# A change to a kernel

A Trainium2 kernel in raw Bass. Each change is traced through the code before it is run; then its result is given, and at the end why.

## The inputs

From the reference program:

~~~python
kernel_name = 'mk_prb_d1_jaxref_r4_bb6ff9'
~~~

The reference program's inputs, by name, type and shape:

~~~text
L0_attn_x: float32 [8, 512, 256]
L0_attn_Wq: float32 [256, 256]
L0_attn_bq: float32 [256]
L0_attn_Wk: float32 [256, 256]
L0_attn_bk: float32 [256]
L0_attn_Wv: float32 [256, 256]
L0_attn_bv: float32 [256]
L0_attn_Wo: float32 [256, 256]
L0_attn_bo: float32 [256]
L0_attn_Aq: float32 [8, 256]
L0_attn_Bq: float32 [256, 8]
L0_attn_Av: float32 [8, 256]
L0_attn_Bv: float32 [256, 8]
L0_ffn_router_w: float32 [256, 8]
L0_ffn_router_b: float32 [8]
L0_ffn_we_gate: float32 [8, 256, 256]
L0_ffn_we_up: float32 [8, 256, 256]
L0_ffn_we_down: float32 [8, 256, 256]
~~~

## The kernel

This version passes the check below. Parts that the changes do not touch are left out, as marked.

~~~python
from contextlib import ExitStack
import concourse.bass as bass
from concourse import mybir
P = 128
ALU = mybir.AluOpType
ACT = mybir.ActivationFunctionType
X = mybir.AxisListType.X
F32 = mybir.dt.float32
F32R = mybir.dt.float32r
I32 = mybir.dt.int32
U32 = mybir.dt.uint32
B, T, C = 8, 512, 256
H, D, R = 16, 16, 8
E = 8
NTOK = B * T
TT = T // P
CC = C // P
G = 4
HG = H // G
UNITS = B * G
NS = HG * TT
STEPS = 2 * TT
EPS = 1e-5
LORA_SCALE = 4.0
ZROW = 96
KROWS = 98
REG_TILES = NTOK // P + 1
REG = REG_TILES * P
SLOT_TILES = 2 * NTOK // P + E
SPARE_TILES = E
ROWS = E * REG + SPARE_TILES * P
C_ID, C_TRI, C_ONE = 0, P, 2 * P
C_IOTA = 3 * P
C_BASE = C_IOTA + TT * E
C_THR = C_BASE + TT * E
C_LOW = C_THR + E * 32
C_P = C_LOW + E * E
C_PAD = C_P + 1
C_END = C_PAD + E
PLAN = {
# ... lines 41 to 45 left out
EPI = ["OT", "NT0", "NT1", "WO0", "WO1", "WO2", "WO3"]
LAST_BATCH = {"NT0", "NT1", "WO0", "WO1", "WO2", "WO3"}
KINDS = {"first": 0, "mid": 1, "last": B - 1}
def uses(kind, g, i):
    out = []
    for name in PLAN.get((g, i), []):
        if kind == "first" and (name in LAST_BATCH or (name == "OT" and g == 0)):
            continue
        if kind == "last" and name == "MT" and g == G - 1:
            continue
        out.append(name)
    return out
def listed(kind):
    return [(g, n) for g in range(G) for i in range(STEPS) for n in uses(kind, g, i)]
N_FIRST, N_MID, N_LAST = len(listed("first")), len(listed("mid")), len(listed("last"))
def misc_before(b, kind, g, name):
    if kind == "start":
        return 0
    if kind == "first":
        return 1 + listed("first").index((g, name))
    if kind == "mid":
        return (b - 1) * N_MID + (1 + N_FIRST + listed("mid").index((g, name)))
    before_last = 1 + N_FIRST + (B - 2) * N_MID
    if kind == "last":
        return before_last + listed("last").index((g, name))
    return before_last + N_LAST + EPI.index(name)
def lora_attention_moe(nc, x, wqT, wkT, wvT, woT, bq, bk, bv, bo, aq, bqT, av, bvT, rw, rb, wg, wu, wd, cst, out):
    qk_scr = nc.dram_tensor("qk_scr", [2, H, 2, D, NTOK], F32).ap()
    v_scr = nc.dram_tensor("v_scr", [NTOK, C], F32).ap()
    xg_scr = nc.dram_tensor("xg_scr", [ROWS, C], F32).ap()
    yg_scr = nc.dram_tensor("yg_scr", [SLOT_TILES * P, C], F32).ap()
    tab_scr = nc.dram_tensor("tab_scr", [P, 2], I32).ap()
    ctx = ExitStack()
    with ctx:
        def sb(name, shape, dt=F32):
            return ctx.enter_context(nc.sbuf_tensor(name, shape, dt))
        def sem(name):
            return ctx.enter_context(nc.semaphore(name))
        def sems(*names):
            return [sem(n) for n in names]
# ... lines 86 to 97 left out
        wd_hi = sb("wd_hi", [P, E, CC, C], F32R)
# ... lines 99 to 115 left out
        both = sb("both", [P, TT, E])
        before = sb("before", [P, TT, E])
# ... lines 118 to 136 left out
        low = sb("low", [P, E, E])
        ends = sb("ends", [P, E])
        past = sb("past", [P, E])
        pastn = sb("pastn", [P, E])
        t_e, t_s, t_o = (sb(n, [P, 1]) for n in ("t_e", "t_s", "t_o"))
        tab_f = sb("tab_f", [P, 2])
        tab_i = sb("tab_i", [P, 2], I32)
        tab_row = sb("tab_row", [1, 2 * P], I32)
        pad_f = sb("pad_f", [P, E])
        pad_i = sb("pad_i", [P, E], I32)
        zero_rows = sb("zero_rows", [P, C])
        stack = sb("stack", [P, G, 2, HG * T], F32R)
        v_st = sb("v_st", [P, TT, C])
        v_aug = sb("v_aug", [P, G, TT, HG, 32])
        with nc.sbuf_tensor("wd_lo", [P, E, CC, C], F32R) as wd_lo:
            pass
        probs = sb("probs", [P, 2, HG * T])
        wgu_lo = stack[:, 2:4, :, :].rearrange("p g a n -> p (g a n)").rearrange("p (e k n) -> p e k n", e=E, k=CC)
        staged = v_aug[:, :, :, :, :].rearrange("p g t h d -> p (g t h d)")
        staged_gu = staged[:, 0:CC * 2 * C].rearrange("p (k n) -> p k n", k=CC)
        staged_d = staged[:, CC * 2 * C:CC * 3 * C].rearrange("p (k n) -> p k n", k=CC)
        nmax = sb("nmax", [P, 2, NS])
        nmax_hi = sb("nmax_hi", [NS, P], F32R)
        nmax_lo = sb("nmax_lo", [NS, P], F32R)
        o_sb = work[:, 0:T]
        on = work[:, T:T + TT * C].rearrange("p (t c) -> p t c", t=TT)
        onT = work[:, T + TT * C:T + TT * C + CC * T].rearrange("p (k n) -> p k n", k=CC)
        res = work[:, 5 * T:5 * T + TT * C].rearrange("p (t c) -> p t c", t=TT)
        yb = work[:, 5 * T + TT * C:5 * T + 3 * TT * C].rearrange("p (k c) -> p k c", k=2 * TT)
        rden = sb("rden", [P, TT, HG, 1])
        pos_g = sb("pos_g", [P, 2 * TT], I32)
        w_g = sb("w_g", [P, 2 * TT])
        def tiles_at(start, n, width):
            return work[:, start:start + n * width].rearrange("p (s c) -> p s c", s=n)
        xg = tiles_at(0, 4, C)
        th, hg, hid = tiles_at(4 * C, 2, C), tiles_at(6 * C, 2, C), tiles_at(8 * C, 2, C)
        yt = tiles_at(10 * C, 2, C)
        xgT = qk_hi[:, :, :].rearrange("p s (l n) -> p s l n", l=2)
        hidT = qk_lo[:, :, :].rearrange("p s (l n) -> p s l n", l=2)
        ident, tri, ones = (consts[:, c:c + P] for c in (C_ID, C_TRI, C_ONE))
        iota_e = consts[:, C_IOTA:C_IOTA + TT * E].rearrange("p (t e) -> p t e", t=TT)
        base_e = consts[:, C_BASE:C_BASE + TT * E].rearrange("p (t e) -> p t e", t=TT)
        s_ps = ctx.enter_context(nc.psum_tensor("s_ps", [P, 4, T], F32))
        st_ps = ctx.enter_context(nc.psum_tensor("st_ps", [P, 2, T], F32))
        o_ps = ctx.enter_context(nc.psum_tensor("o_ps", [P, T], F32))
        misc = ctx.enter_context(nc.psum_tensor("misc", [P, T], F32))
        p_ps, a_xt_ps, v_ps = s_ps[:, 0:2, :], s_ps[:, 2:4, :], st_ps
        rt_ps, rk_ps = o_ps, misc
        prep_ps = [misc, o_ps, p_ps[:, 0, :], p_ps[:, 1, :]]
        gu_ps, dn_ps, xt_ps, ht_ps = s_ps[:, 0:2, :], s_ps[:, 2:4, :], st_ps, [o_ps, misc]
        epi_banks = {"OT": misc, "NT0": s_ps[:, 0, :], "NT1": s_ps[:, 1, :], "WO0": s_ps[:, 2, :], "WO1": s_ps[:, 3, :],
                     "WO2": st_ps[:, 0, :], "WO3": st_ps[:, 1, :]}
        def bank_of(kind, name):
            return epi_banks[name] if kind == "epi" else misc
        w_in, staged_in, whi_done, wlo_done = sems("w_in", "staged_in", "whi_done", "wlo_done")
        settled, bvw, setup = sems("settled", "bvw", "setup")
        prep_full, prep_done = sems("prep_full", "prep_done")
        x_ld = sems("x_ld0", "x_ld1")
        ln_chain, guessed, newton_chain, rstd_done, ln_done = sems("ln_chain", "guessed", "newton_chain", "rstd_done", "ln_done")
        axt_full, xnT_done, qk_full, hi_done, lo_done = sems("axt_full", "xnT_done", "qk_full", "hi_done", "lo_done")
        qk_out = sems("qk_out0", "qk_out1")
        v_full, v_copied, v_out = sems("v_full", "v_copied", "v_out")
        rt_full, logits_done, route_chain, route_ready = sems("rt_full", "logits_done", "route_chain", "route_ready")
        rk_full, row_done, rank_chain, egap_done, pos_ready = sems("rk_full", "row_done", "rank_chain", "egap_done", "pos_ready")
        scattered, ct_full = sems("scattered", "ct_full")
        tab_chain, tab_ready, tab_out, tab_in, rows_ready = sems("tab_chain", "tab_ready", "tab_out", "tab_in", "rows_ready")
        halves_set, zeroed, pad_out, spare_out = sems("halves_set", "zeroed", "pad_out", "spare_out")
        xg_in = [sem(f"xg_in{s}") for s in range(4)]
        y_out = sems("y_out0", "y_out1")
        first_rows_in, rows_in, ones_in, xlo_done, hlo_done = sems("first_rows_in", "rows_in", "ones_in", "xlo_done", "hlo_done")
        xt_full, xgT_done, gu_full, th_done, hg_chain, h_done = sems("xt_full", "xgT_done", "gu_full", "th_done", "hg_chain", "h_done")
        ht_full, hT_done, dn_full, y_done = sems("ht_full", "hT_done", "dn_full", "y_done")
        misc_full, misc_free = sems("misc_full", "misc_free")
        stack_in = [sem(f"stack_in{g}") for g in range(G)]
        max_in = [sem(f"max_in{g}") for g in range(G)]
        s_full, max_done, st_full, exp_done = sems("s_full", "max_done", "st_full", "exp_done")
        av_done, vst_in, vaug_done, osb_ready = sems("av_done", "vst_in", "vaug_done", "osb_ready")
        mt_chain, ot_chain = sems("mt_chain", "ot_chain")
        posg_done, wg_done, yb_in, comb_chain, comb_done = sems("posg_done", "wg_done", "yb_in", "comb_chain", "comb_done")
        res_in, res_out = sems("res_in", "res_out")
        N_W = 15
        LO_SLOTS = (2, 3)
        STACK_DMAS = 5
        SETUPS = 2
        NEWTON = 3
        LN_LINKS, NEWTON_LINKS = TT + 4, 4 * NEWTON
        ROUTE_LINKS, RANK_LINKS = 10, 5
        COMB_LINKS = 3
        TABLE_LINKS = 13
        block = ctx.enter_context(nc.Block())
        def chain(eng, signal, start):
            n = [0]
            def link(ins):
                n[0] += 1
                ins.then_inc(signal, 1)
                eng.wait_ge(signal, start + n[0])
            return link, n
        def settle(eng):
            eng.sem_inc(settled, 1)
        def wait_if(eng, signal, value):
            if not isinstance(value, int) or value > 0:
                eng.wait_ge(signal, value)
        def projections(eng, body):
            body(0, 0, 3)
            with eng.Fori(0, (B - 4) // 2) as i:
                body(2 * i + 1, 1, 3)
                body(2 * i + 2, 0, 3)
            for a in range(B - 3, B):
                body(a, a % 2, min(3, B - 1 - a))
        def zero_pads(eng, experts):
            eng.wait_ge(zeroed, 1)
            eng.wait_ge(tab_ready, 1)
            rows = [eng.value_load(pad_i[0:1, e:e + 1], min_val=e * REG, max_val=e * REG + NTOK) for e in experts]
            for row in rows:
                eng.dma_start(xg_scr[bass.ds(row, P), :], zero_rows[:, :]).then_inc(pad_out, 16)
        def slot_tiles(eng, step):
            for s in (-2, -1, 0, 1):
                step(s, s // 2, s)
            turns = (SLOT_TILES - 4) // 8
            with eng.Fori(0, turns) as i:
                for c in range(2, 10):
                    step(8 * i + c, 4 * i + c // 2, c)
            for s in range(8 * turns + 2, SLOT_TILES + 1):
                step(s, s // 2, s)
        def batches(eng, body):
            body(0, "first")
            with eng.Fori(1, B - 1) as b:
                body(b, "mid")
            body(B - 1, "last")
        def rows_of(dram, a):
            return dram[bass.ds(a * T, T), :].rearrange("(t p) c -> p t c", p=P)
        @block.sync
        def _(sp):
            def load_x(a, s):
                sp.dma_start(x_in[:, s, :, :], rows_of(x, a)).then_inc(x_ld[s], 16)
            def store_qk(a, m):
                sp.wait_ge(lo_done, 4 * a + (m + 1))
                settle(sp)
                for part, src in ((0, qk_hi), (1, qk_lo)):
                    sp.dma_start(qk_scr[m % 2, 8 * (m // 2):8 * (m // 2) + 8, part, :, bass.ds(a * T, T)],
                                 src[:, m % 2, :].bitcast(F32)).then_inc(qk_out[m % 2], 16)
            def load_stack(a, g):
                cols, hs = bass.ds(a * T, T), slice(HG * g, HG * g + HG)
                q_pair = qk_scr[0, hs, :, :, cols].rearrange("h l d n -> (l d) h n")
                k_pair = qk_scr[1, hs, :, :, cols].rearrange("h l d n -> (l d) h n")
                k_hi, k_lo = (qk_scr[1, hs, p, :, cols].rearrange("h d n -> d h n") for p in (0, 1))
                for row, j, src in ((0, 0, q_pair), (32, 0, q_pair), (0, 1, k_pair), (32, 1, k_lo), (48, 1, k_hi)):
                    dst = stack[row:row + src.shape[0], g, j, :].bitcast(F32).rearrange("p (h n) -> p h n", h=HG)
                    sp.dma_start(dst, src).then_inc(stack_in[g], 16)
            def load_max(b, g, freed):
                sp.wait_ge(misc_free, freed)
                for row, src in ((ZROW, nmax_hi), (ZROW + 1, nmax_lo)):
                    sp.dma_start(stack[row:row + 1, g, 0, :].bitcast(F32).rearrange("p (r q) -> p r q", r=NS),
                                 src[:, :].bitcast(F32)).then_inc(max_in[g], 16)
# ... lines 291 to 304 left out
            def expert_weights(e):
                wait_if(sp, wlo_done, e)
                settle(sp)
                for src, dst in ((wg, staged_gu[:, :, 0:C]), (wu, staged_gu[:, :, C:2 * C]), (wd, staged_d)):
                    sp.dma_start(dst, src[bass.ds(e, 1), :, :].rearrange("e (k p) n -> p (e k) n", p=P)).then_inc(staged_in, 16)
            def fixed_rows(g, signal):
                for rows, j in ((slice(64, ZROW), slice(0, 2)), (slice(ZROW, KROWS), slice(1, 2))):
                    sp.dma_start(stack[rows, g, j, :].bitcast(F32), stack[rows, 0, j, :].bitcast(F32)).then_inc(signal, 16)
            def load_table():
                sp.wait_ge(tab_ready, 1)
                sp.dma_start(tab_scr, tab_i[:, :]).then_inc(tab_out, 16)
                zero_pads(sp, range(E // 2))
                sp.wait_ge(tab_out, 16)
                sp.dma_start(tab_row[:, :], tab_scr.rearrange("(o p) c -> o (p c)", o=1)).then_inc(tab_in, 16)
# ... lines 319 to 343 left out
            def load_v(b):
                wait_if(sp, vaug_done, G * b)
                if not isinstance(b, int):
                    settle(sp)
                sp.dma_start(v_st[:, :, :], rows_of(v_scr, b)).then_inc(vst_in, 16)
            def load_xg(s, c):
                n = sp.value_load(tab_row[0:1, bass.ds(2 * s, 1)], min_val=0, max_val=ROWS // P - 1)
                wait_if(sp, xt_full, s - 3)
                sp.dma_start(xg[:, c % 4, :], xg_t[bass.ds(n, 1), :, :].rearrange("o p c -> (o p) c")).then_inc(xg_in[c % 4], 16)
            def expert_step(s, half, c):
                if c == -2:
                    for k in range(3):
                        load_xg(k, k)
                if c + 5 < SLOT_TILES:
                    load_xg(s + 5, c + 5)
                if c == -2:
                    sp.wait_ge(v_out, 16 * B)
                    for q in range(2):
                        sp.wait_ge(qk_out[q], 64 * B)
                    load_max(0, 0, 1)
                    fixed_rows(1, first_rows_in)
                    load_stack(0, 1)
                    load_v(0)
                if c >= 1:
                    sp.wait_ge(y_done, s)
                    sp.dma_start(yg_scr[bass.ds(P * s - P, P), :], yt[:, (c - 1) % 2, :]).then_inc(y_out[(c - 1) % 2], 16)
            slot_tiles(sp, expert_step)
            def load_res(d):
                wait_if(sp, res_out, 16 * d)
                if not isinstance(d, int):
                    settle(sp)
                sp.dma_start(res, rows_of(x, d)).then_inc(res_in, 16)
            def store_out(d, freed):
                sp.wait_ge(misc_free, freed)
                if not isinstance(d, int):
                    settle(sp)
                sp.dma_start(rows_of(out, d), res).then_inc(res_out, 16)
            sp.wait_ge(gu_full, SLOT_TILES)
            for g in LO_SLOTS:
                fixed_rows(g, rows_in)
                load_stack(0, g)
            sp.wait_ge(dn_full, SLOT_TILES)
            for s in range(2):
                sp.wait_ge(y_out[s], 16 * (SLOT_TILES // 2))
            def attention(b, kind):
                if kind != "first":
                    sp.wait_ge(st_full, NS * G * b)
                    settle(sp)
                    load_stack(b, 3)
                else:
                    load_res(0)
                def max_of_next(g):
                    load_max(b if g < 3 else b + 1, (g + 1) % G, misc_before(b, kind, g, "MT") + 1)
                def next_stack(g):
                    sp.wait_ge(st_full, NS * G * b + NS * (g + 1))
                    settle(sp)
                    load_stack(b + 1, g)
                max_of_next(0)
                if kind != "last":
                    load_v(b + 1)
                    next_stack(0)
                max_of_next(1)
                if kind != "last":
                    next_stack(1)
                if kind != "first":
                    store_out(b - 1, misc_before(b, kind, 1, "WO3") + 1)
                max_of_next(2)
                if kind != "last":
                    next_stack(2)
                    if kind != "first":
                        load_res(b)
                    max_of_next(3)
                elif kind != "first":
                    load_res(b)
            batches(sp, attention)
            for t in range(TT):
                sp.wait_ge(misc_free, misc_before(0, "epi", 0, f"WO{t}") + 1)
                sp.dma_start(out[(B - 1) * T + P * t:(B - 1) * T + P * t + P, :], res[:, t, :]).then_inc(res_out, 16)
            sp.wait_ge(res_out, 16 * (B - 1 + TT))
        @block.tensor
        def _(pe):
            pe.wait_ge(w_in, 16 * N_W)
            for k, (lo_a, lo_b) in enumerate(((aq_s, bqT_s), (av_s, bvT_s))):
                for c in range(CC):
                    last = pe.matmul(prep_ps[k][:, C * c:C * c + C], lo_a[:, P * c:P * c + P], lo_b[:, :], start=True, stop=True)
                last.then_inc(prep_full, 1)
            pe.matmul(prep_ps[2][:, 0:E], ones[0:1, :], rb_row[:, :], start=True, stop=True).then_inc(prep_full, 1)
            pe.wait_ge(bvw, 1)
            for k in range(CC):
                pe.matmul(prep_ps[3][:, 0:C], bv_wide[:, k, :], wo_s[:, k, :], start=(k == 0), stop=False)
            pe.matmul(prep_ps[3][:, 0:C], ones[0:1, :], bo_row[:, :], start=False, stop=True).then_inc(prep_full, 1)
            def transpose_x(a, s):
                pe.wait_ge(ln_done, TT * a + TT)
                for k in range(CC):
                    wait_if(pe, xnT_done, 2 * a - 1 + k)
                    for t in range(TT):
                        last = pe.transpose(a_xt_ps[:, k, P * t:P * t + P], xn[:, s, t, P * k:P * k + P], ident)
                    last.then_inc(axt_full, 1)
            def ranks(a):
                pe.wait_ge(route_ready, a + 1)
                wait_if(pe, row_done, a)
                pe.matmul(rk_ps[:, 0:TT * E], tri, both[:, :, :].rearrange("p t e -> p (t e)"), start=True, stop=False)
                pe.matmul(rk_ps[:, 0:TT * E], ones, before[:, :, :].rearrange("p t e -> p (t e)"), start=False, stop=True)\
                    .then_inc(rk_full, 1)
            def project(a, s, more):
# ... lines 449 to 463 left out
                for m in range(4):
# ... lines 465 to 469 left out
                    if m == 1:
                        ranks(a)
                        if more == 0:
                            pe.wait_ge(logits_done, B)
                            pe.matmul(rt_ps[:, 0:E], ones, seen[:, :], start=True, stop=True).then_inc(ct_full, 1)
                    if m == 2 and more:
                        transpose_x(a + 1, 1 - s)
            transpose_x(0, 0)
            pe.wait_ge(prep_done, 4)
            projections(pe, project)
            def use(b, kind, g, name):
                bank = bank_of(kind, name)
                after = {"NT1": "NT0", "WO1": "WO0", "WO2": "WO0", "WO3": "WO0"}.get(name, name) if kind == "epi" else name
                wait_if(pe, misc_free, misc_before(b, kind, g, after))
                if name == "MT":
                    u1, par = (0, 0) if kind == "start" else (G * b + g + 1, (g + 1) % 2)
                    pe.wait_ge(max_done, NS * (u1 + 1))
                    last = pe.transpose(bank[0:NS, 0:P], nmax[:, par, :], ident)
                elif name == "OT":
                    w = UNITS - 1 if kind == "epi" else G * b + g - 1
                    pe.wait_ge(osb_ready, w + 1)
                    for t in range(TT):
                        last = pe.transpose(bank[:, P * t:P * t + P], o_sb[:, P * t:P * t + P], ident)
                elif name in ("NT0", "NT1"):
                    k = int(name[2])
                    for t in range(TT):
                        last = pe.transpose(bank[:, P * t:P * t + P], on[:, t, P * k:P * k + P], ident)
                else:
                    t = int(name[2])
                    for k in range(CC):
                        last = pe.matmul(bank[:, 0:C], onT[:, k, P * t:P * t + P], wo_s[:, k, :], start=(k == 0), stop=(k == CC - 1))
                last.then_inc(misc_full, 1)
            def score(v, g, k):
                j, t = k // TT, k % TT
                wait_if(pe, max_done, NS * v + (k - 3))
                pe.matmul(s_ps[:, k % 4, :], stack[0:ZROW, g, 0, T * j + P * t:T * j + P * t + P],
                          stack[0:ZROW, g, 1, T * j:T * j + T], start=True, stop=True).then_inc(s_full, 1)
            pe.wait_ge(row_done, B)
            pe.wait_ge(lo_done, 4 * B)
            pe.wait_ge(v_copied, 2 * B)
            pe.wait_ge(xnT_done, 2 * B)
            pe.wait_ge(stack_in[0], 16 * STACK_DMAS)
            for k in range(NS):
                score(0, 0, k)
            use(0, "start", 0, "MT")
            pe.wait_ge(wlo_done, E)
            pe.wait_ge(tab_in, 16)
            pe.wait_ge(tab_ready, 1)
            pe.wait_ge(max_done, NS)
            pe.wait_ge(misc_free, 1)
            expert_reg = [pe.alloc_register(f"expert_{k}") for k in range(4)]
            def expert_of(c):
                return pe.snap(expert_reg[c % 4], min_val=0, max_val=E - 1)
            def transpose_tile(s, half, c):
                pe.wait_ge(xg_in[c % 4], tile_loads(s, c))
                wait_if(pe, xlo_done, s - 1)
                for k in range(CC):
                    last = pe.transpose(xt_ps[:, c % 2, P * k:P * k + P], xg[:, c % 4, P * k:P * k + P], ident)
                last.then_inc(xt_full, 1)
            def tile_loads(s, c):
                return 16 * (s // 4 + 1) if isinstance(s, int) else 4 * s + (16 - 4 * (c % 4))
            def load_expert(s, c):
                pe.reg_load(expert_reg[c % 4], tab_row[0:1, bass.ds(2 * s + 1, 1)])
            def product(dst, xT, w_hi, w_lo, e, between=None):
                for k in range(CC):
                    if k == CC - 1 and between:
                        between()
                    for l, w in ((0, w_hi), (0, w_lo), (1, w_hi)):
                        last = pe.matmul(dst, xT[:, l, P * k:P * k + P], w[:, bass.ds(e, 1), k, :].rearrange("p o n -> p (o n)"),
                                         start=(k == 0 and w is w_hi and l == 0), stop=(k == CC - 1 and l == 1))
                return last
            def gate_up(s, c):
                e = expert_of(c)
                pe.wait_ge(xlo_done, s + 1)
                wait_if(pe, h_done, s - 1)
                next_expert = (lambda: load_expert(s + 1, c + 1)) if c + 1 < SLOT_TILES else None
                product(gu_ps[:, c % 2, :], xgT[:, c % 2, :, :], wgu_hi, wgu_lo, e, next_expert).then_inc(gu_full, 1)
            def transpose_hidden(s, c):
                pe.wait_ge(h_done, s + 1)
                wait_if(pe, hlo_done, s - 1)
                for k in range(CC):
                    last = pe.transpose(ht_ps[c % 2][:, P * k:P * k + P], hid[:, c % 2, P * k:P * k + P], ident)
                last.then_inc(ht_full, 1)
            def down(s, c):
                e = expert_of(c)
                pe.wait_ge(hlo_done, s + 1)
                wait_if(pe, y_done, s - 1)
                product(dn_ps[:, c % 2, 0:C], hidT[:, c % 2, :, :], wd_hi, wd_lo, e).then_inc(dn_full, 1)
            def expert_step(s, half, c):
                if 0 <= c + 1 < SLOT_TILES:
                    gate_up(s + 1, c + 1)
                if 0 <= c < SLOT_TILES:
                    transpose_hidden(s, c)
                if c + 3 < SLOT_TILES:
                    transpose_tile(s + 3, half, c + 3)
                if c >= 1:
                    down(s - 1, c - 1)
            load_expert(0, 0)
            transpose_tile(0, 0, 0)
            slot_tiles(pe, expert_step)
            def score_t(u, g, n):
                t, j = n // HG, n % HG
                wait_if(pe, exp_done, NS * u + (n - 1))
                pe.matmul(st_ps[:, n % 2, :], stack[0:KROWS, g, 1, T * j + P * t:T * j + P * t + P],
                          stack[0:KROWS, g, 0, T * j:T * j + T], start=True, stop=True).then_inc(st_full, 1)
            def attend(w, g, t, half):
                if t == 0 and half == 0:
                    pe.wait_ge(vaug_done, w + 1)
                    wait_if(pe, osb_ready, w)
                pe.wait_ge(exp_done, NS * w + HG * (t + 1))
                n = T // 2 * half
                for j in range(HG):
                    last = pe.matmul(o_ps[32 * j:32 * j + 32, n:n + T // 2], v_aug[:, g, t, j, :],
                                     probs[:, t % 2, T * j + n:T * j + n + T // 2],
                                     start=(t == 0 and half == 0), stop=(t == TT - 1 and half == 1), tile_position=(0, 32 * j))
                if half == 1:
                    last.then_inc(av_done, 1)
            pe.wait_ge(y_done, SLOT_TILES)
            pe.wait_ge(hlo_done, SLOT_TILES)
            pe.wait_ge(h_done, SLOT_TILES)
            pe.wait_ge(stack_in[1], 16 * STACK_DMAS)
            pe.wait_ge(first_rows_in, 16 * 2)
            for k in range(NS):
                score(1, 1, k)
            pe.wait_ge(rows_in, 16 * 2 * len(LO_SLOTS))
            def attention(b, kind):
                for g in range(G):
                    u = G * b + g
                    ahead = kind != "last" or g < 2
                    for i in range(STEPS):
                        if i == 0:
                            pe.wait_ge(max_in[g], 32 * b + 32)
                            if ahead:
                                a = b if g < 2 else b + 1
                                pe.wait_ge(stack_in[(g + 2) % G], 16 * STACK_DMAS * a + 16 * STACK_DMAS)
                        for q in range(2):
                            score_t(u, g, 2 * i + q)
                            if ahead:
                                score(u + 2, (g + 2) % G, 2 * i + q)
                            if q == 0:
                                for name in uses(kind, g, i):
                                    use(b, kind, g, name)
                            elif i >= 2:
                                attend(u, g, i // 2 - 1, i % 2)
                            elif kind != "first" or g > 0:
                                attend(u - 1, (g - 1) % G, TT - 1, i)
# ... lines 616 to 621 left out
        def _(act):
            def copy_xnT(a, s):
                wait_if(act, rt_full, a - 1)
                for k in range(CC):
                    act.wait_ge(axt_full, 2 * a + (k + 1))
                    act.copy(xnT[:, s, k, :], a_xt_ps[:, k, :]).then_inc(xnT_done, 1)
            def weight_exp(a):
                act.wait_ge(route_ready, a + 1)
                act.activation(egap[:, :], gap[:, :], ACT.Exp).then_inc(egap_done, 1)
            def project(a, s, more):
# ... lines 632 to 646 left out
                for src, dst in ((staged_gu, wgu_hi), (staged_d, wd_hi)):
                    act.copy(dst[:, bass.ds(a, 1), :, :].rearrange("p e k n -> p (e k) n"), src).then_inc(whi_done, 1)
                if more == 0:
                    zero_pads(act, range(E // 2, E))
# ... lines 651 to 653 left out
            def tokens_high(s, c):
                act.wait_ge(xt_full, s + 1)
                wait_if(act, gu_full, s - 1)
                act.copy(xgT[:, c % 2, 0, :], xt_ps[:, c % 2, 0:C]).then_inc(xgT_done, 1)
            def expert_step(s, half, c):
                p = c % 2
                if 0 <= c + 1 < SLOT_TILES:
                    act.wait_ge(gu_full, s + 2)
                    wait_if(act, h_done, s)
                    act.activation(th[:, 1 - p, :], gu_ps[:, 1 - p, 0:C], ACT.Tanh, scale=0.5).then_inc(th_done, 1)
                if 0 <= c < SLOT_TILES:
                    act.wait_ge(ht_full, s + 1)
                    wait_if(act, dn_full, s - 1)
                    act.copy(hidT[:, p, 0, :], ht_ps[p][:, 0:C]).then_inc(hT_done, 1)
                if c + 3 < SLOT_TILES:
                    tokens_high(s + 3, c + 3)
# ... lines 670 to 672 left out
            slot_tiles(act, expert_step)
            def use(b, kind, g, name):
                if name in ("NT0", "NT1"):
                    act.wait_ge(misc_full, misc_before(b, kind, g, name) + 1)
                    act.copy(onT[:, int(name[2]), :], bank_of(kind, name)[:, :]).then_inc(misc_free, 1)
            def out_copy(w):
                act.wait_ge(av_done, TT * (w + 1))
                wait_if(act, ot_chain, w)
                act.copy(o_sb, o_ps[:, :]).then_inc(osb_ready, 1)
            act.wait_ge(dn_full, SLOT_TILES)
            for s in range(2):
                act.wait_ge(y_out[s], 16 * (SLOT_TILES // 2))
            def attention(b, kind):
                for g in range(G):
                    u = G * b + g
                    for i in range(STEPS):
                        for q in range(2):
                            n = 2 * i + q
                            t, j = n // HG, n % HG
                            if n == 4 and (kind != "first" or g > 0):
                                out_copy(u - 1)
                            act.wait_ge(st_full, NS * u + (n + 1))
                            if j == 0:
                                wait_if(act, av_done, TT * u + (t - 1))
                            act.activation(probs[:, t % 2, T * j:T * j + T], st_ps[:, n % 2, :],
                                           ACT.Exp, scale=float(D) ** -0.5).then_inc(exp_done, 1)
                        for name in uses(kind, g, i):
                            use(b, kind, g, name)
# ... lines 701 to 705 left out
        def _(dve):
# ... lines 707 to 724 left out
            def normalise(a, s):
                dve.wait_ge(rstd_done, a + 1)
                wait_if(dve, scattered, 16 * 2 * TT * (a - 1))
                for t in range(TT):
                    dve.tensor_scalar(xn[:, s, t, :], x_in[:, s, t, :], moments[:, s, t, 0:1], rstd[:, s, t:t + 1],
                                      ALU.subtract, ALU.mult).then_inc(ln_done, 1)
            def low_part(a, m):
                dve.wait_ge(hi_done, 4 * a + (m + 1))
                dve.scalar_tensor_tensor(qk_lo[:, m % 2, :], p_ps[:, m % 2, :], bias_qk[:, m % 2, m // 2:m // 2 + 1],
                                         qk_hi[:, m % 2, :].bitcast(F32), ALU.add, ALU.subtract).then_inc(lo_done, 1)
# ... lines 735 to 822 left out
            def output_rows():
                link, n = chain(dve, tab_chain, TABLE_LINKS)
                link(dve.tensor_tensor(shift[:, :], ends[:, :], tiles_of[:, :], ALU.subtract))
                link(dve.tensor_scalar(shift[:, :], shift[:, :], float(P), None, ALU.mult))
                link(dve.tensor_tensor(shift[:, :], shift[:, :], consts[:, C_BASE:C_BASE + E], ALU.subtract))
                link(dve.tensor_tensor(is_e[:, :, :], e_all[:, :, :].rearrange("p t c -> p (t c)").unsqueeze(2).to_broadcast([P, B * TT * 2, E]),
                                       consts[:, C_IOTA:C_IOTA + E].unsqueeze(1).to_broadcast([P, B * TT * 2, E]), ALU.is_equal))
                link(dve.tensor_tensor(is_e[:, :, :], is_e[:, :, :], shift[:, :].unsqueeze(1).to_broadcast([P, B * TT * 2, E]), ALU.mult))
                link(dve.tensor_reduce(moved[:, :], is_e[:, :, :], X, ALU.add))
                link(dve.tensor_tensor(moved[:, :], moved[:, :], pos_all[:, :, :].rearrange("p t c -> p (t c)"), ALU.add))
                dve.tensor_copy(y_row[:, :], moved[:, :]).then_inc(rows_ready, 1)
# ... lines 834 to 851 left out
            projections(dve, project)
            def use(b, kind, g, name):
                n, bank = misc_before(b, kind, g, name) + 1, bank_of(kind, name)
                if name == "MT":
                    dve.wait_ge(misc_full, n)
                    v = 0 if kind == "start" else G * b + g + 1
                    if kind != "start":
                        dve.wait_ge(max_in[g], 32 * b + 32)
                    dve.tensor_copy(nmax_hi[:, :], bank[0:NS, 0:P]).then_inc(mt_chain, 1)
                    dve.wait_ge(mt_chain, v + 1)
                    dve.tensor_tensor(nmax_lo[:, :], bank[0:NS, 0:P], nmax_hi[:, :].bitcast(F32), ALU.subtract).then_inc(misc_free, 1)
                elif name == "OT":
                    w, gw = (UNITS - 1, G - 1) if kind == "epi" else (G * b + g - 1, (g - 1) % G)
                    o4 = bank[:, :].rearrange("p (t h n) -> p t h n", t=TT, h=HG)
                    dve.wait_ge(misc_full, n)
                    dve.reciprocal(rden[:, :, :, :], o4[:, :, :, D:D + 1]).then_inc(ot_chain, 1)
                    dve.wait_ge(ot_chain, w + 1)
                    dst = on[:, :, D * HG * gw:D * HG * gw + D * HG].rearrange("p t (h d) -> p t h d", h=HG)
                    dve.tensor_tensor(dst, o4[:, :, :, 0:D], rden[:, :, :, :].to_broadcast([P, TT, HG, D]), ALU.mult)\
                       .then_inc(misc_free, 1)
                elif name[0:2] == "WO":
                    t = int(name[2])
                    d = B - 1 if kind == "epi" else b - 1
                    dve.wait_ge(misc_full, n)
                    if t == 0:
                        dve.wait_ge(comb_done, d + 1)
                    dve.tensor_tensor(res[:, t, :], bank[:, 0:C], res[:, t, :], ALU.add).then_inc(misc_free, 1)
            def maxima(v, g, k):
                dve.wait_ge(s_full, NS * v + (k + 1))
                dve.tensor_reduce(nmax[:, g % 2, k:k + 1], s_ps[:, k % 4, :], X, ALU.max, negate=True).then_inc(max_done, 1)
            for k in range(NS):
                maxima(0, 0, k)
            use(0, "start", 0, "MT")
            def tokens_low(s, c):
                dve.wait_ge(xgT_done, s + 1)
                q = c % 2
                dve.tensor_tensor(xgT[:, q, 1, :], xt_ps[:, q, 0:C], xgT[:, q, 0, :].bitcast(F32), ALU.subtract).then_inc(xlo_done, 1)
            def expert_step(s, half, c):
                p = c % 2
                if 0 <= c + 1 < SLOT_TILES:
                    dve.wait_ge(th_done, s + 2)
                    dve.scalar_tensor_tensor(hg[:, 1 - p, :], th[:, 1 - p, :], 1.0, gu_ps[:, 1 - p, 0:C], ALU.add, ALU.mult)\
                       .then_inc(hg_chain, 1)
                    dve.wait_ge(hg_chain, s + 2)
                    wait_if(dve, ht_full, s)
                    dve.tensor_tensor(hid[:, 1 - p, :], gu_ps[:, 1 - p, C:2 * C], hg[:, 1 - p, :], ALU.mult).then_inc(h_done, 1)
                if 0 <= c < SLOT_TILES:
                    dve.wait_ge(hT_done, s + 1)
                    dve.tensor_tensor(hidT[:, p, 1, :], ht_ps[p][:, 0:C], hidT[:, p, 0, :].bitcast(F32), ALU.subtract).then_inc(hlo_done, 1)
                if c + 3 < SLOT_TILES:
                    tokens_low(s + 3, c + 3)
                if c >= 1:
                    dve.wait_ge(dn_full, s)
                    q = (c - 1) % 2
                    wait_if(dve, y_out[q], 16 * ((s - 1) // 2) if isinstance(s, int) else 8 * s - (8 if q == 0 else 16))
                    dve.tensor_copy(yt[:, q, :], dn_ps[:, q, 0:C]).then_inc(y_done, 1)
            tokens_low(0, 0)
            slot_tiles(dve, expert_step)
            for k in range(NS):
                maxima(1, 1, k)
            output_rows()
            for s in range(2):
                dve.wait_ge(y_out[s], 16 * (SLOT_TILES // 2))
            def attention(b, kind):
                for g in range(G):
                    for i in range(STEPS):
                        if kind != "last" or g < 2:
                            maxima(G * b + g + 2, g, 2 * i)
                            maxima(G * b + g + 2, g, 2 * i + 1)
                        for name in uses(kind, g, i):
                            use(b, kind, g, name)
            batches(dve, attention)
            for name in EPI:
                use(0, "epi", 0, name)
        @block.gpsimd
        def _(pool):
            def refine(a, s):
                pool.wait_ge(guessed, a + 1)
                link, n = chain(pool, newton_chain, NEWTON_LINKS * a)
                for k in range(NEWTON):
                    link(pool.tensor_tensor(newton[:, :], rstd[:, s, :], rstd[:, s, :], ALU.mult))
                    link(pool.tensor_tensor(newton[:, :], newton[:, :], half_var[:, s, :], ALU.mult))
                    link(pool.tensor_tensor(newton[:, :], three_halves[:, :], newton[:, :], ALU.subtract))
                    link(pool.tensor_tensor(rstd[:, s, :], rstd[:, s, :], newton[:, :], ALU.mult))
                pool.sem_inc(rstd_done, 1)
                assert n[0] == NEWTON_LINKS, n
            def scatter(a, s):
                pool.wait_ge(pos_ready, a + 1)
                settle(pool)
                for t in range(TT):
                    for c in range(2):
                        pool.indirect_dma_start(xg_scr, bass.IndirectOffsetOnAxis(pos_b[:, t, c:c + 1], 0), xn[:, s, t, :], None)\
                            .then_inc(scattered, 16)
            def project(a, s, more):
                if more >= 2:
                    refine(a + 2, s)
                scatter(a, s)
            pool.wait_ge(halves_set, 1)
            refine(0, 0)
            pool.memset(stack[64:ZROW, 0, :, :].rearrange("p a n -> p (a n)").bitcast(F32), 0.0).then_inc(setup, 1)
            pool.memset(stack[ZROW:KROWS, 0, 1, :].bitcast(F32), 1.0).then_inc(setup, 1)
            pool.wait_ge(setup, SETUPS)
            refine(1, 1)
            projections(pool, project)
            def place_v(b, g):
                pool.wait_ge(vst_in, 16 * b + 16)
                wait_if(pool, av_done, TT * G * b + (TT * g - 12) if not isinstance(b, int) or b > 0 else 0)
                settle(pool)
                src = v_st[:, :, D * HG * g:D * HG * g + D * HG].rearrange("p t (h d) -> p t h d", h=HG)
                pool.tensor_copy(v_aug[:, g, :, :, 0:D], src).then_inc(vaug_done, 1)
            def gather(b):
                settle(pool)
                pool.tensor_copy(pos_g[:, :], y_row[:, bass.ds(2 * TT * b, 2 * TT)]).then_inc(posg_done, 1)
                pool.tensor_copy(w_g[:, :], w_all[:, bass.ds(TT * b, TT), :].rearrange("p t c -> p (t c)")).then_inc(wg_done, 1)
                pool.wait_ge(posg_done, b + 1)
                settle(pool)
                for k in range(2 * TT):
                    pool.indirect_dma_start(yb[:, k, :], None, yg_scr, bass.IndirectOffsetOnAxis(pos_g[:, k:k + 1], 0))\
                        .then_inc(yb_in, 16)
            def combine(b):
# ... lines 972 to 976 left out
                pool.wait_ge(comb_chain, start + 1)
                settle(pool)
                pool.tensor_tensor(yb, yb, w_g[:, :].unsqueeze(2).to_broadcast([P, 2 * TT, C]), ALU.mult).then_inc(comb_chain, 1)
                y2 = yb.rearrange("p (t c) n -> p t c n", c=2)
                pool.wait_ge(comb_chain, start + 2)
                settle(pool)
                pool.tensor_tensor(res, res, y2[:, :, 0, :], ALU.add).then_inc(comb_chain, 1)
                pool.wait_ge(comb_chain, start + 3)
                settle(pool)
                last = pool.tensor_tensor(res, res, y2[:, :, 1, :], ALU.add)
                last.then_inc(comb_done, 1)
                pool.wait_ge(comb_done, b + 1)
            pool.wait_ge(wlo_done, E)
            pool.memset(v_aug[:, :, :, :, :].rearrange("p g t h d -> p (g t h) d")[:, :, D:32], 1.0).then_inc(ones_in, 1)
            pool.wait_ge(ones_in, 1)
            for g in range(G - 1):
                place_v(0, g)
            pool.wait_ge(rows_ready, 1)
            for s in range(2):
                pool.wait_ge(y_out[s], 16 * (SLOT_TILES // 2))
            def attention(b, kind):
                place_v(b, G - 1)
                gather(b)
                if kind != "last":
                    place_v(b + 1, 0)
                    place_v(b + 1, 1)
                combine(b)
                if kind != "last":
                    place_v(b + 1, 2)
            batches(pool, attention)
def _constants():
    import numpy as np
    c = np.zeros((P, C_END), np.float32)
    c[:, C_ID:C_ID + P] = np.eye(P)
    c[:, C_TRI:C_TRI + P] = np.triu(np.ones((P, P)), 1)
    c[:, C_ONE:C_ONE + P] = 1.0
    c[:, C_IOTA:C_IOTA + TT * E] = np.tile(np.arange(E), TT)
    c[:, C_BASE:C_BASE + TT * E] = np.tile(np.arange(E) * REG, TT)
    c[:, C_THR:C_THR + E * 32] = np.tile(np.arange(32) * P, E)
# ... lines 1016 to 1019 left out
def kernel(**inputs):
# ... lines 1021 to 1033 left out
    for name, v in given.items():
        arrays[f"in_{name}"] = np.ascontiguousarray(v)
        args.append(nc.dram_tensor(f"in_{name}", v.shape, mybir.dt.from_np(v.dtype), kind="ExternalInput").ap())
    args.append(nc.dram_tensor("out_0", (NTOK, C), F32, kind="ExternalOutput").ap())
# ... lines 1038 to 1041 left out
~~~

## The check

Each version is built for the chip and then run in the instruction-level simulator with its race detector on. The run must end, and the outputs must be finite and agree with the reference within bounds. A version can fail by a data race, a semaphore race, a deadlock, NaN or inf, wrong values, a read of memory that it has not written, or a refusal by the build. The simulator fills memory that was never written with NaN and refuses most reads of bytes that still belong to an earlier tile.

## Change 1, to the kernel above

~~~diff
--- before.py
+++ after.py
@@ -146,6 +146,7 @@
         pad_i = sb("pad_i", [P, E], I32)
         zero_rows = sb("zero_rows", [P, C])
         stack = sb("stack", [P, G, 2, HG * T], F32R)
+        q_now = sb("q_now", [ZROW, T], F32R)
         v_st = sb("v_st", [P, TT, C])
         v_aug = sb("v_aug", [P, G, TT, HG, 32])
         with nc.sbuf_tensor("wd_lo", [P, E, CC, C], F32R) as wd_lo:
@@ -183,10 +184,14 @@
         p_ps, a_xt_ps, v_ps = s_ps[:, 0:2, :], s_ps[:, 2:4, :], st_ps
         rt_ps, rk_ps = o_ps, misc
         prep_ps = [misc, o_ps, p_ps[:, 0, :], p_ps[:, 1, :]]
-        gu_ps, dn_ps, xt_ps, ht_ps = s_ps[:, 0:2, :], s_ps[:, 2:4, :], st_ps, [o_ps, misc]
+        gu_ps, xt_ps, ht_ps = s_ps[:, 0:2, :], st_ps, [o_ps, misc]
+        dn_ps = s_ps[:, 2, :].rearrange("p (s n) -> p s n", s=2)
+        early_ps = s_ps[:, 3, :]
         epi_banks = {"OT": misc, "NT0": s_ps[:, 0, :], "NT1": s_ps[:, 1, :], "WO0": s_ps[:, 2, :], "WO1": s_ps[:, 3, :],
                      "WO2": st_ps[:, 0, :], "WO3": st_ps[:, 1, :]}
         def bank_of(kind, name):
+            if kind == "start":
+                return early_ps
             return epi_banks[name] if kind == "epi" else misc
         w_in, staged_in, whi_done, wlo_done = sems("w_in", "staged_in", "whi_done", "wlo_done")
         settled, bvw, setup = sems("settled", "bvw", "setup")
@@ -209,6 +214,7 @@
         misc_full, misc_free = sems("misc_full", "misc_free")
         stack_in = [sem(f"stack_in{g}") for g in range(G)]
         max_in = [sem(f"max_in{g}") for g in range(G)]
+        q_now_in = sem("q_now_in")
         s_full, max_done, st_full, exp_done = sems("s_full", "max_done", "st_full", "exp_done")
         av_done, vst_in, vaug_done, osb_ready = sems("av_done", "vst_in", "vaug_done", "osb_ready")
         mt_chain, ot_chain = sems("mt_chain", "ot_chain")
@@ -249,14 +255,18 @@
             rows = [eng.value_load(pad_i[0:1, e:e + 1], min_val=e * REG, max_val=e * REG + NTOK) for e in experts]
             for row in rows:
                 eng.dma_start(xg_scr[bass.ds(row, P), :], zero_rows[:, :]).then_inc(pad_out, 16)
-        def slot_tiles(eng, step):
+        def slot_tiles(eng, step, early=None, between=None):
             for s in (-2, -1, 0, 1):
                 step(s, s // 2, s)
-            turns = (SLOT_TILES - 4) // 8
-            with eng.Fori(0, turns) as i:
-                for c in range(2, 10):
-                    step(8 * i + c, 4 * i + c // 2, c)
-            for s in range(8 * turns + 2, SLOT_TILES + 1):
+            for v in range(2):
+                with eng.Fori(0, HG) as j:
+                    for q in range(2 * TT):
+                        step(8 * HG * v + 8 * j + (q + 2), 4 * HG * v + 4 * j + (q + 2) // 2, q + 2)
+                        if early:
+                            early(v, j, q)
+                if between:
+                    between(v)
+            for s in range(2 * 8 * HG + 2, SLOT_TILES + 1):
                 step(s, s // 2, s)
         def batches(eng, body):
             body(0, "first")
@@ -360,14 +370,13 @@
                     sp.wait_ge(v_out, 16 * B)
                     for q in range(2):
                         sp.wait_ge(qk_out[q], 64 * B)
-                    load_max(0, 0, 1)
                     fixed_rows(1, first_rows_in)
                     load_stack(0, 1)
                     load_v(0)
                 if c >= 1:
                     sp.wait_ge(y_done, s)
                     sp.dma_start(yg_scr[bass.ds(P * s - P, P), :], yt[:, (c - 1) % 2, :]).then_inc(y_out[(c - 1) % 2], 16)
-            slot_tiles(sp, expert_step)
+            slot_tiles(sp, expert_step, between=lambda v: load_max(0, 0, 1) if v == 0 else None)
             def load_res(d):
                 wait_if(sp, res_out, 16 * d)
                 if not isinstance(d, int):
@@ -508,15 +517,9 @@
             pe.wait_ge(lo_done, 4 * B)
             pe.wait_ge(v_copied, 2 * B)
             pe.wait_ge(xnT_done, 2 * B)
-            pe.wait_ge(stack_in[0], 16 * STACK_DMAS)
-            for k in range(NS):
-                score(0, 0, k)
-            use(0, "start", 0, "MT")
             pe.wait_ge(wlo_done, E)
             pe.wait_ge(tab_in, 16)
             pe.wait_ge(tab_ready, 1)
-            pe.wait_ge(max_done, NS)
-            pe.wait_ge(misc_free, 1)
             expert_reg = [pe.alloc_register(f"expert_{k}") for k in range(4)]
             def expert_of(c):
                 return pe.snap(expert_reg[c % 4], min_val=0, max_val=E - 1)
@@ -566,7 +569,23 @@
                     down(s - 1, c - 1)
             load_expert(0, 0)
             transpose_tile(0, 0, 0)
-            slot_tiles(pe, expert_step)
+            def early(v, j, q):
+                t = q // 2
+                if q == 0:
+                    pe.wait_ge(q_now_in, j + (HG * v + 1))
+                if q % 2 == 0:
+                    pe.matmul(early_ps, q_now[:, P * t:P * t + P], stack[0:ZROW, v, 1, bass.ds(T * j, T)],
+                              start=True, stop=True).then_inc(s_full, 1)
+                else:
+                    pe.wait_ge(max_done, TT * j + (NS * v + t + 1))
+            def between(v):
+                if v == 0:
+                    use(0, "start", 0, "MT")
+                    pe.wait_ge(misc_free, 1)
+                    pe.wait_ge(stack_in[1], 16 * STACK_DMAS)
+                    pe.wait_ge(first_rows_in, 16 * 2)
+            pe.wait_ge(stack_in[0], 16 * STACK_DMAS)
+            slot_tiles(pe, expert_step, early, between)
             def score_t(u, g, n):
                 t, j = n // HG, n % HG
                 wait_if(pe, exp_done, NS * u + (n - 1))
@@ -587,10 +606,6 @@
             pe.wait_ge(y_done, SLOT_TILES)
             pe.wait_ge(hlo_done, SLOT_TILES)
             pe.wait_ge(h_done, SLOT_TILES)
-            pe.wait_ge(stack_in[1], 16 * STACK_DMAS)
-            pe.wait_ge(first_rows_in, 16 * 2)
-            for k in range(NS):
-                score(1, 1, k)
             pe.wait_ge(rows_in, 16 * 2 * len(LO_SLOTS))
             def attention(b, kind):
                 for g in range(G):
@@ -879,9 +894,6 @@
             def maxima(v, g, k):
                 dve.wait_ge(s_full, NS * v + (k + 1))
                 dve.tensor_reduce(nmax[:, g % 2, k:k + 1], s_ps[:, k % 4, :], X, ALU.max, negate=True).then_inc(max_done, 1)
-            for k in range(NS):
-                maxima(0, 0, k)
-            use(0, "start", 0, "MT")
             def tokens_low(s, c):
                 dve.wait_ge(xgT_done, s + 1)
                 q = c % 2
@@ -906,9 +918,15 @@
                     wait_if(dve, y_out[q], 16 * ((s - 1) // 2) if isinstance(s, int) else 8 * s - (8 if q == 0 else 16))
                     dve.tensor_copy(yt[:, q, :], dn_ps[:, q, 0:C]).then_inc(y_done, 1)
             tokens_low(0, 0)
-            slot_tiles(dve, expert_step)
-            for k in range(NS):
-                maxima(1, 1, k)
+            def early(v, j, q):
+                if q % 2 == 0:
+                    k = TT * j + q // 2
+                    dve.wait_ge(s_full, TT * j + (NS * v + q // 2 + 1))
+                    dve.tensor_reduce(nmax[:, v, bass.ds(k, 1)], early_ps, X, ALU.max, negate=True).then_inc(max_done, 1)
+            def between(v):
+                if v == 0:
+                    use(0, "start", 0, "MT")
+            slot_tiles(dve, expert_step, early, between)
             output_rows()
             for s in range(2):
                 dve.wait_ge(y_out[s], 16 * (SLOT_TILES // 2))
@@ -989,6 +1007,14 @@
             pool.wait_ge(wlo_done, E)
             pool.memset(v_aug[:, :, :, :, :].rearrange("p g t h d -> p (g t h) d")[:, :, D:32], 1.0).then_inc(ones_in, 1)
             pool.wait_ge(ones_in, 1)
+            for v in range(2):
+                pool.wait_ge(stack_in[v], 16 * STACK_DMAS)
+                if v == 1:
+                    pool.wait_ge(first_rows_in, 16 * 2)
+                with pool.Fori(0, HG) as j:
+                    pool.tensor_copy(q_now[:, :], stack[0:ZROW, v, 0, bass.ds(T * j, T)].bitcast(F32)).then_inc(q_now_in, 1)
+                    pool.wait_ge(s_full, TT * j + (NS * v + TT))
+                    settle(pool)
             for g in range(G - 1):
                 place_v(0, g)
             pool.wait_ge(rows_ready, 1)
~~~

### Trace

1. The diff in order:
 - `q_now`, new SBUF [96, 512] F32R, 2048 bytes per partition.
 - `dn_ps` moves from banks 2 and 3 of `s_ps` to the two halves of bank 2. `early_ps` is bank 3, and `bank_of("start", …)` returns it.
 - New semaphore `q_now_in`.
 - `slot_tiles` becomes two `Fori` loops with the hooks `early` and `between`.
 - SP: `load_max(0, 0, 1)` moves to `between` at v == 0.
 - PE: the scores of units 0 and 1 and the start "MT" move into the hooks, and waits on `max_done`, `misc_free`, `stack_in[1]` and `first_rows_in` move.
 - DVE: maxima of units 0 and 1 move likewise.
 - Pool: fills `q_now` per head.

2. Loop indices. SLOT_TILES = 64 + 8 = 72, HG = TT = 4, NS = 16. The first trip v=0, j=0, q=0 gives s = 2, c = 2, half = 1. A middle trip v=1, j=0, q=0 gives s = 34, half = 17. The last, v=1, j=3, q=7, gives s = 65. The tail then runs 66 to 72. Residues of s and c agree modulo 4, since 32v + 8j is a multiple of 8, so `tile_loads`, `expert_reg[c % 4]` and the `y_out` values hold. At the seam, c=9 loads register 10 % 4 = 2, and c=2 reads register 2.

3. Early scores. Does the order of k agree with the old one? Formerly j = k // TT and t = k % TT; now k = TT*j + q//2, the same. PE waits `q_now_in` for 1 at v=0, j=0, 4 at j=3, and 8 at v=1, j=3; Pool raises it once per copy. After each even q PE writes bank 3, and after the following odd q it waits for `max_done` = TT*j + NS*v + t + 1, ending at 32. DVE waits for the matching `s_full`. One score is therefore in bank 3 at a time, reduced before the next is written.

4. `q_now` reuse. All four matmuls that read `q_now` have completed before it is overwritten. Source rows 0–63 are covered by `stack_in[v]`; rows 64–95 of slot 0 by Pool's memset and its `setup` wait, those of slot 1 by `first_rows_in`. PE also reads the key side of the stack directly. It waits on `stack_in[0]` before the loop and on `stack_in[1]` and `first_rows_in` in `between`, while the slot-0 memset reaches it through `q_now_in`. The copy is SBUF to SBUF on GpSimd, which is legal.

5. Start "MT". PE waits for `max_done` ≥ 16, transposes `nmax[:, 0, :]` into bank 3 and raises `misc_full` to 1. DVE reads the bank, writes `nmax_hi` and `nmax_lo`, and raises `misc_free` to 1, for which PE waits before unit 1 uses bank 3. DVE's `misc_full` wait also puts its next `nmax` writes after the transpose. Can SP's wait inside `load_max` stall the tiles? SP sits after step 33, having issued loads up to tile 38. PE at step 33 needs only tile 36 and `between` asks nothing further of SP, so no cycle forms.

6. Removed waits. Banks 0 and 1 are freed of projections by `lo_done`, banks 2 and 3 of transposes by `xnT_done`, `misc` of ranks by `row_done`; all three waits remain on PE. The attention phase starts with `max_done` at 32, the value `score(2, …)` builds upon. Place_v is merely later, and PE still waits on `vaug_done`.

7. Down projection: are the two halves of bank 2 still safe under the old wait? PE runs
 `wait_if(pe, y_done, s - 1)` then `product(dn_ps[:, c % 2, 0:C], …)`,
 and DVE runs `dve.wait_ge(dn_full, s)` then `dve.tensor_copy(yt[:, q, :], dn_ps[:, q, 0:C]).then_inc(y_done, 1)`.
 Tile 0 uses bytes 0–1023 of bank 2 and tile 1 bytes 1024–2047. `down(1, 1)` waits for `y_done` ≥ 0, which is no wait at all. `down(2, 2)` waits for `y_done` ≥ 1, so the copy of tile 1 may be open. In general `down(s)` leaves the copy of tile s-1 unordered. The bytes are disjoint, but the bank and all four quadrants are shared.

8. Does another wait close that gap? Take `down(10)`, in PE's step 11. Before it come `gate_up(12)` with `xlo_done` ≥ 13 and `h_done` ≥ 11; `transpose_hidden(11)` with `h_done` ≥ 12 and `hlo_done` ≥ 10; `transpose_tile(14)` with `xlo_done` ≥ 13; and its own `hlo_done` ≥ 11. On DVE, step 10 runs hid of tile 11 (`h_done` 12), the low part of tile 10 (`hlo_done` 11), `tokens_low(13)` (`xlo_done` 14), and only then the copy of tile 9. Every wait is met before that copy. `xg_in` for tile 14 comes from SP's step 9, after SP waited for `y_done` 8 only. ACT's signals are not consumed here beyond those counts.

9. Do the new hooks close it? Step 10 is q = 0 of j = 1: PE issues a score and does not wait for DVE. The wait at q = 1 follows step 11, hence follows `down(10)`. For odd q, the wait after step s concerns a reduction DVE issued after step s-1, so the copy in DVE's step s is again not covered. The steps at the head and tail (such as 66 to 72) have no hook waits at all.

10. Consequence. The Trainium skill's PSUM page says a TensorE write and a VectorE read on the same bank and quadrant at once is a collision, even with disjoint columns, and that guarding must be by bank rather than by address. Accumulation bits are not the trouble: `down(s)` starts after `down(s-1)` has finished on the in-order PE, and the VectorE read does not depend on the bits. The old layout put the two tiles in banks 2 and 3, where the one-tile lag was sound.

11. Space: `q_now` adds 2 KiB. The total cannot be formed, because allocations are in left-out lines. The overlay of `wd_lo` on `probs` keeps its size match, 16384 bytes each, as `q_now` is allocated before both.

12. Weighing. Indices, early scores, the MT handoff and the moved waits all close. What stays open is bank 2: PE may write tile s while DVE copies tile s-1, with no semaphore path between. It is met first in the opening tiles, before any output exists. Actual timing may often keep the two apart, but a detector working from ordering should report a PSUM bank conflict.

Verdict before the run: it fails with a data race (chance of passing: 30 in 100).

### Result

The version failed with a data race.

~~~text
PsumBankConflict: PSUM bank conflict (core 0): PE WRITE(s_ps) and the earlier DVE READ(s_ps) both use PSUM bank 2, partitions 0-31, and nothing orders them: the earlier instruction is DVE instruction #455 and engine PE is only synchronized with DVE instructions through #453.
Prior Instruction I-7493 : DVE TensorCopy wait:S[dn_full]>=1 out=[dt.float32@work_set+2560:[[7168, 128], [1, 256]]] in=[dt.float32@s_ps_set+1024:[[2048, 128], [1, 256]]]  update:S[y_done]++1
Current Instruction I-1975 :  PE Matmult out=[dt.float32@s_ps_set+1280:[[2048, 128], [1, 256]]] in=[dt.float32r@wd_hi_set:R[PE_tmp_1973][[4096, 128], [1, 256]], dt.float32r@qk_lo_set+512:[[1024, 128], [1, 128]]] start_tensor_calc=True stop_tensor_calc=False tile_size=(128, 128) tile_position=(0, 0) 
~~~

## Trying a fix

Step 7 found it. The matmul at `s_ps_set+1280` is `down(1, 1)`; the DVE copy #455 reads tile 0 at `s_ps_set+1024`, also bank 2. PE knows DVE only through #453, the `hlo_done` 2 subtraction. Each `down(s)` must wait for tile s-1's copy, `y_done` ≥ s.

~~~diff
--- before.py
+++ after.py
@@ -557,5 +557,5 @@
                 e = expert_of(c)
                 pe.wait_ge(hlo_done, s + 1)
-                wait_if(pe, y_done, s - 1)
+                wait_if(pe, y_done, s)
                 product(dn_ps[:, c % 2, 0:C], hidT[:, c % 2, :, :], wd_hi, wd_lo, e).then_inc(dn_full, 1)
             def expert_step(s, half, c):
~~~

`down(s)` now follows the DVE copy of tile s-1, so bank 2 has one user at a time. The new risk is a cycle, but that copy sits in DVE's step s and needs only PE's step s, while `down(s)` is in PE's step s+1. Tile 0 needs no wait, and no count or space changes. A second fault in the early scores or in left-out lines could still show; steps 3 to 6 found none. Chance of passing: 88 in 100.

The patched version passed the check.

The pass bears out the cause and shows no second fault behind it; the patched version was not run on a chip. The patch cures the fault: `down(s)` now starts after the copy of tile s-1. It gives up the overlap of that copy with `down(s)`, so the two halves of `dn_ps` no longer double-buffer, but the early scores keep bank 3. No other use of `dn_ps` needs mending. The copy of tile s-1 needs more than PE's step s: it also waits through `y_out` for SP's store of tile s-3. SP issues that store in its step s-2, so there is still no cycle.

## Why change 1 failed

The deciding rule is the Trainium skill's PSUM page: a TensorE write and a VectorE read of one bank and quadrant collide even at disjoint columns. Before the change, tiles alternated between banks 2 and 3, so `y_done` ≥ s-1 covered tile s-2, the last user of the same bank. The page reports error 1004 and wrong data for such overlaps, so on a chip the output is at risk whenever the two overlap in time (not run).

The trace in hindsight. The verdict before the run was right, and by the true cause. Step 7 decided it, and step 8 recounts correctly. Step 9 holds for the waits on `max_done` but misses one exception among the hooks: after step 33 PE waits for `misc_free` in `between`, and DVE raises it after its copy of tile 32, so `down(33)` was ordered. The other tiles were not helped by it.

Step 2 has one false detail: "c=9 loads register 10 % 4 = 2, and c=2 reads register 2". In step c=9, `gate_up(s + 1, c + 1)` calls `load_expert` for c+2 = 11, register 3. The next step, c=2, reads register 3 in `gate_up` and register 1 in `down`. The seam still holds.

Step 11 left the space total open because of left-out lines. The build got as far as simulation, and the patched version passed, which settles that doubt.

To carry over. When double buffers that sat in separate PSUM banks are packed into one bank, recheck every writer's wait against the other half's reader, because a lag of one tile that was safe across banks leaves a TensorE write and a VectorE read unordered within one bank.
